# A change to a kernel

A Trainium2 kernel in Tile. Each change is traced through the code before it is run; then its result is given, and at the end why.

## The inputs

From the reference program:

~~~python
kernel_name = 'mk_prb_d1_jaxref_r4_f2f730'
~~~

The reference program's inputs, by name, type and shape:

~~~text
L0_attn_x: float32 [16, 512, 256]
L0_attn_Wq: float32 [256, 256]
L0_attn_Wk: float32 [256, 256]
L0_attn_Wv: float32 [256, 256]
L0_attn_Wo: float32 [256, 256]
L0_ffn_router_w: float32 [32, 256]
L0_ffn_router_bias: float32 [32]
L0_ffn_gate_w: float32 [32, 128, 256]
L0_ffn_up_w: float32 [32, 128, 256]
L0_ffn_down_w: float32 [32, 256, 128]
L0_ffn_sgate_w: float32 [512, 256]
L0_ffn_sup_w: float32 [512, 256]
L0_ffn_sdown_w: float32 [256, 512]
~~~

## The kernel

This version passes the check below. Parts that the changes do not touch are left out, as marked.

~~~python
from contextlib import ExitStack
import numpy as np
import concourse.bass as bass
import concourse.tile as tile
from concourse import mybir
from concourse._compat import with_exitstack
from concourse.ap import dram_disjoint_views
# ... lines 8 to 13 stand in the diff
ALU = mybir.AluOpType
AX = mybir.AxisListType
PSUM = bass.MemoryType.PSUM
DRAM = bass.MemoryType.DRAM
P = 128
B, S, D = 16, 512, 256
NT = S // P
T = B * NT
NH, DH, HP = 16, 16, 32
# ... lines 23 to 32 stand in the diff
LOWEST = -3e38
ROPE_BASE = 10000.0
LAG = 10
ROUNDS = B * 2 * 10
# ... lines 37 to 65 stand in the diff
    causal = const.tile([P, S], BF16, tag="causal", name="causal")
    nc.gpsimd.memset(causal, 0.0)
    nc.gpsimd.affine_select(
        out=causal[:, S - P :], in_=causal[:, S - P :], compare_op=ALU.is_ge, fill=MASKED, base=0,
        pattern=[[-1, P]], channel_multiplier=1,
    )
    junk = const.tile([P, S], BF16, tag="junk", name="junk")
    tri = const.tile([P, P], BF16, tag="tri", name="tri")
    ones = const.tile([P, P], BF16, tag="ones", name="ones")
    nc.gpsimd.memset(ones, 1.0)
    nc.gpsimd.affine_select(
        out=tri, in_=ones, compare_op=ALU.is_gt, fill=0.0, base=0,
        pattern=[[1, P]], channel_multiplier=-1,
# ... lines 79 to 85 left out
    sd_sb = const.tile([P, HS // P, D], F32, tag="sd", name="sd_sb")
    nc.scalar.dma_start(sg_sb, sg.rearrange("(c p) h -> p c h", p=P))
    nc.scalar.dma_start(su_sb, su.rearrange("(c p) h -> p c h", p=P))
    nc.scalar.dma_start(sd_sb, sd.rearrange("(c p) d -> p c d", p=P))
    wqkv_sb = const.tile([P, 2, 3 * D], F32, tag="wqkv", name="wqkv_sb")
    wo_sb = const.tile([P, 2, D], F32, tag="wo", name="wo_sb")
    rope_sb = const.tile([P, NT, 2, DH // 2], F32, tag="rope", name="rope_sb")
    nc.scalar.dma_start(wqkv_sb, wqkv.rearrange("(c p) e -> p c e", p=P))
# ... lines 94 to 130 stand in the diff
            for u, w in ((0, sg_sb), (1, su_sb)):
                for c in range(2):
                    nc.tensor.matmul(
                        ps[:, u, :], lhsT=w[:, c, m * P : (m + 1) * P], rhs=hold["xt"][:, c, :],
                        start=(c == 0), stop=(c == 1),
                    )
            glu(pool, hold["h"][:, m, :], ps, f"s{name}_{m}")
        def down():
            hold["py"] = bank([P, 2, D], f"psd_{name}")
            down_half(0)
        def down_half(il):
            for m in range(HS // P):
                nc.tensor.matmul(
# ... lines 144 to 174 stand in the diff
            if dn:
                out.append((1.7, dn[0]))
            if gu:
                out.append((1.7, gu[2]))
            if dn:
# ... lines 180 to 186 stand in the diff
    qk = [fixed.tile([P, 2 * NH, HP], F32, tag=f"qk{i}", name=f"qk{i}") for i in range(2)]
    va = [
        [fixed.tile([P, NH, HP], F32, tag=f"va{s}{i}", name=f"va{s}{i}") for i in range(NT)]
        for s in range(2)
    ]
    top = [
# ... lines 193 to 198 stand in the diff
            nc.gpsimd.memset(qk[i][:, NH:, DH : DH + 1], -1.0)
        for s in range(2):
            for i in range(NT):
                nc.gpsimd.memset(va[s][i], 0.0)
                nc.gpsimd.memset(va[s][i][:, :, DH : DH + 1], 1.0)
# ... lines 204 to 209 stand in the diff
        hot = big.tile([P, T, TOPK, E], BF16, tag="hot", name="hot")
        posr = big.tile([P, T, TOPK], F32, tag="posr", name="posr")
        cum = [big.tile([P, E], BF16, tag=f"cum{k}", name=f"cum{k}") for k in range(2)]
        nc.gpsimd.memset(cum[0], 0.0)
        power = big.tile([P, NT], F32, tag="power", name="power")
        nc.gpsimd.memset(power, -0.5)
        iota_e = big.tile([P, E], F32, tag="iota_e", name="iota_e")
        nc.gpsimd.iota(
# ... lines 218 to 243 stand in the diff
            for i in range(NT):
                nc.vector.bn_stats(bn[:, i, :], xin[b][:, i, :])
                nc.vector.bn_aggr(mv[:, i, :], bn[:, i, :])
            rs = work.tile([P, NT], F32, tag="rs", name=f"rs_{b}")
            nc.gpsimd.tensor_scalar_add(rs, mv[:, :, 1], EPS)
            nc.gpsimd.tensor_tensor(rs, rs, power, ALU.pow)
            xn = work.tile([P, NT, ROW], F32, tag="xn", name=f"xn_{b}", bufs=4)
            for i in range(NT):
                nc.gpsimd.tensor_scalar(
# ... lines 253 to 259 stand in the diff
            return xn
        def turn(b, xn):
            pool, tag = ((ps_q, "q"), (ps_k, "k"))[b % 2]
            pt = pool.tile([P, 2, S], F32, tag=tag, name=f"ptx_{b}")
            for c in range(2):
                for i in range(NT):
                    nc.tensor.transpose(
                        pt[:, c, i * P : (i + 1) * P], xn[:, i, c * P : (c + 1) * P], ident
                    )
            xts[b] = work.tile([P, 2, S], F32, tag="xt", name=f"xt_{b}")
# ... lines 270 to 276 stand in the diff
                    nc.tensor.matmul(
                        pl[i * E : (i + 1) * E, :], lhsT=rw_sb[:, c, :],
                        rhs=xts[b][:, c, i * P : (i + 1) * P],
                        start=(c == 0), stop=(c == 1), skip_group_check=True,
                    )
            lt = work.tile([P, P], F32, tag="lt", name=f"lt_{b}", bufs=2)
            nc.scalar.copy(lt, pl)
            logits[b] = lt
        def choose(b):
            ts = slice(b * NT, (b + 1) * NT)
# ... lines 287 to 305 left out
            wt = wts[b] = work.tile([P, NT, TOPK], F32, tag="wt", name=f"wt_{b}")
# ... lines 307 to 314 left out
            bf = before[b] = work.tile([P, NT, E], BF16, tag="before", name=f"before_{b}")
# ... lines 316 to 321 left out
        def rank(b):
            ts = slice(b * NT, (b + 1) * NT)
# ... lines 324 to 326 left out
            picked = work.tile([P, NT, TOPK, E], F32, tag="picked", name=f"picked_{b}", bufs=2)
            nc.vector.tensor_tensor(
                picked, hot[:, ts, :, :], pr.unsqueeze(2).to_broadcast([P, NT, TOPK, E]), ALU.mult
            )
            nc.vector.tensor_reduce(posr[:, ts, :], picked, AX.X, ALU.add)
            wt = wts.pop(b)
            ssum = work.tile([P, NT], F32, tag="ssum", name=f"ssum_{b}")
# ... lines 334 to 346 stand in the diff
            issue_stores()
            if it + 2 < B:
# ... lines 349 to 357 stand in the diff
                steps[b] = shared_steps(epool, b, 0, xts[b][:, :, : 2 * P], xin[b][:, 0:2, :])
                gu = steps[b][1]
            if it >= 3:
                dn = steps.pop(it - 3)[2]
            if gu:
                gu[0]()
            if 1 <= it < B + 1:
                turn(it - 1, xns[it - 1])
# ... lines 366 to 371 left out
            if 1 <= it < B + 1:
                route(it - 1)
            if gu:
                gu[2]()
            if 1 <= it < B + 1:
                choose(it - 1)
            if 2 <= it < B + 2:
                rank(it - 2)
# ... lines 380 to 402 stand in the diff
            iota_k.unsqueeze(1).to_broadcast([P, E, KMAX]),
            ALU.is_gt,
        )
        nblk = big.tile([P, E], F32, tag="nblk", name="nblk")
        nc.vector.tensor_reduce(nblk, over, AX.X, ALU.add)
        ends = [const.tile([P, E], F32, tag=f"ends{k}", name=f"ends{k}") for k in range(2)]
        nc.vector.tensor_copy(ends[0], nblk)
        end, nxt = ends
        step = 1
        while step < E:
            nc.vector.tensor_copy(nxt[:, :step], end[:, :step])
# ... lines 414 to 426 stand in the diff
            )
# ... lines 428 to 488 stand in the diff
            for c in range(BC):
                for dc in range(2):
                    nc.tensor.transpose(
                        pt[:, dc, c * P : (c + 1) * P], rows[:, c, dc * P : (dc + 1) * P], ident
                    )
            xt[n] = pool.tile([P, 2, BLK], F32, tag="xbt", name=f"xbt_{n}", bufs=3)
            nc.scalar.copy(xt[n], pt)
        def gate_up(n):
# ... lines 497 to 515 stand in the diff
            py = bank([P, BC, D], f"py_{n}")
# ... lines 517 to 523 stand in the diff
            yb = pool.tile([P, BC, D], F32, tag="yb", name=f"yb_{n}", bufs=3)
            weight = wrow.pop(n)
            for c in range(BC):
                nc.scalar.mul(yb[:, c, :], py[:, c, :], weight[:, c : c + 1])
            ybs[n] = yb
        def add_up(n):
            yb, rows = ybs.pop(n), xb.pop(n)
            for c in range(BC):
                nc.gpsimd.indirect_dma_start(
                    out=moe[c],
                    out_offset=bass.IndirectOffsetOnAxis(
                        ap=rows[:, c, ID_AT : ID_AT + 1].bitcast(I32), axis=0
                    ),
                    in_=yb[:, c, :], in_offset=None, compute_op=ALU.add,
                )
        def first(n):
            if n == -2:
                for k in range(3):
# ... lines 542 to 584 stand in the diff
                qts[b] = work.tile([P, NC, S], F32, tag="qt", name=f"qt_{b}")
            tok = slice(i * P, (i + 1) * P)
# ... lines 587 to 593 stand in the diff
            pq3 = pqk.rearrange("p (a e) -> p a e", e=half)
            tcos = work.tile([P, 4 * NH, half], F32, tag="tcos", name=f"tcos_{b}_{i}", bufs=1)
            tsin = work.tile([P, 4 * NH, half], F32, tag="tsin", name=f"tsin_{b}_{i}", bufs=1)
            for dst, s in ((tcos, 0), (tsin, 1)):
                nc.vector.tensor_tensor(
                    dst, pq3,
                    rope_sb[:, i, s, :].unsqueeze(1).to_broadcast([P, 4 * NH, half]),
                    ALU.mult,
# ... lines 602 to 604 left out
            nc.vector.tensor_tensor(
                qk[i % 2][:, :, :half], c4[:, :, 0, :], s4[:, :, 1, :], ALU.subtract
            )
            nc.vector.tensor_tensor(
                qk[i % 2][:, :, half:DH], c4[:, :, 1, :], s4[:, :, 0, :], ALU.add
            )
        def project_v(b, i):
            tok = slice(i * P, (i + 1) * P)
# ... lines 613 to 619 stand in the diff
        def turn(b, i, dst, h0):
            tok = slice(i * P, (i + 1) * P)
            pt = bank([P, NC, P], f"pt_{b}_{i}_{h0}")
            for c in range(NC):
# ... lines 624 to 629 left out
        def scores(r):
# ... lines 631 to 653 left out
            for n in range(max(len(job) for job in jobs)):
                for job in jobs:
                    if n < len(job):
                        dst, lhsT, rhs = job[n]
                        nc.tensor.matmul(dst, lhsT=lhsT, rhs=rhs, start=True, stop=True)
            if r < ROUNDS:
                for c, i, col in BLOCKS_Q[s // 2]:
                    n = (i + 1) * P
                    for h in range(2):
                        at = (g0 + h) * HP + DH
# ... lines 664 to 675 left out
        def cut():
            for pe, j in uncut:
                for _, _, col in BLOCKS_K[j]:
                    diag = pe[:, :, col : col + P]
                    nc.gpsimd.affine_select(
                        out=diag, in_=diag, compare_op=ALU.is_ge, fill=0.0, base=0,
                        pattern=[[0, 2], [1, P]], channel_multiplier=-1,
                    )
            uncut.clear()
        def maxima(b, p, c):
# ... lines 686 to 688 left out
            dst = qts[b][:, 2 * p + c, :]
            nc.vector.tensor_tensor(dst, dst, pt, ALU.add)
        pos_o = {}
        def values(b, p, c):
# ... lines 693 to 705 left out
        def normalized(b, p, c):
            oc = pos_o.pop((b, p, c))
            if c == 0:
                ots[b, p] = work.tile([P, NT, P], F32, tag="ot", name=f"ot_{b}_{p}")
# ... lines 710 to 715 left out
            nc.vector.tensor_tensor(
# ... lines 717 to 720 left out
                rs.unsqueeze(3).to_broadcast([P, NT, 4, DH]),
                ALU.mult,
            )
        def turned(b, p):
            ot = ots.pop((b, p))
            pt = bank([P, S], f"pto_{b}_{p}")
            for i in range(NT):
# ... lines 728 to 738 stand in the diff
                for c in range(2):
                    nc.tensor.matmul(
# ... lines 741 to 748 stand in the diff
        for b in range(B):
            for p in range(2):
# ... lines 751 to 763 stand in the diff
                    r = 20 * b + LAG + 1 + 2 * i
                    at(r, 1.75, lambda b=b, i=i: project(b + 1, i))
# ... lines 766 to 795 stand in the diff
            for cost, step in fill[:2]:
                step()
            del fill[:2]
# ... lines 799 to 836 stand in the diff
        bounds = {0: 0, R_MOE: 1, R_LAST: 2}
        ends = {0: R_MOE, 1: R_LAST, 2: ROUNDS + 6}
        for r in range(last):
            if r in bounds:
# ... lines 841 to 843 left out
                level = (sum(c for c, _ in state["fill"]) + sum(busy[r:until])) / (until - r)
# ... lines 845 to 849 left out
            owed = owed + level - busy[r] if r < ROUNDS + 6 else 1e9
            todo = list(events.get(r, []))
            while state["fill"] and owed > state["fill"][0][0] / 2:
                cost, step = state["fill"].pop(0)
                step()
                owed -= cost
                if todo:
# ... lines 857 to 866 stand in the diff
    import concourse.bacc as bacc
    from concourse.bass_utils import run_bass_kernel_spmd
    given = {k: np.asarray(v) for k, v in inputs.items()}
    def heads_first(name):
        return given[name].transpose(0, 2, 1).reshape(E, 2, P, H).transpose(0, 2, 1, 3).reshape(E, P, D)
    inv = (1.0 / ROPE_BASE ** (np.arange(0, DH, 2, dtype=np.float32) / DH)).astype(np.float32)
    angle = np.outer(np.arange(S, dtype=np.float32), inv)
    arrays = {
        "x": given["L0_attn_x"],
        "wqkv": np.concatenate([given[f"L0_attn_W{c}"].T for c in "qkv"], axis=1),
        "wo": given["L0_attn_Wo"].T,
        "rope": np.stack([np.cos(angle), np.sin(angle)], axis=1).astype(np.float32),
        "rw": given["L0_ffn_router_w"].T,
        "rb": given["L0_ffn_router_bias"],
        "wexp": np.concatenate(
            [
# ... lines 883 to 891 stand in the diff
    }
    arrays = {f"in_{k}": np.ascontiguousarray(v) for k, v in arrays.items()}
    nc = bacc.Bacc("TRN2", target_bir_lowering=False, num_devices=1)
    args = [
        nc.dram_tensor(k, v.shape, mybir.dt.from_np(v.dtype), kind="ExternalInput").ap()
# ... lines 897 to 902 left out
~~~

## The check

Each version is built for the chip and then run in the instruction-level simulator with its race detector on. The run must end, and the outputs must be finite and agree with the reference within bounds. A version can fail by a data race, a semaphore race, a deadlock, NaN or inf, wrong values, a read of memory that it has not written, or a refusal by the build. The simulator fills memory that was never written with NaN and refuses most reads of bytes that still belong to an earlier tile. Tile gives a tile its slot at its first write; tiles of one tag take their slots in the order in which the code first writes them, while other ready work may be reordered; a deadlock over slots is found when the kernel is built.

## Change 1, to the kernel above

~~~diff
--- before.py
+++ after.py
@@ -8,6 +8,7 @@
 from concourse.masks import make_identity
 F32 = mybir.dt.float32
 BF16 = mybir.dt.bfloat16
+F16 = mybir.dt.float16
 I32 = mybir.dt.int32
 U32 = mybir.dt.uint32
 AF = mybir.ActivationFunctionType
@@ -23,10 +24,12 @@
 NC = NH * HP // P
 E, H, TOPK = 32, 128, 4
 HS = H * TOPK
-BLK = 256
-BC = BLK // P
-NBLK = (B * S * TOPK + E * (BLK - 1)) // BLK
-KMAX = B * S // BLK
+HB = 128
+BLK, BC = 2 * HB, 2
+NBLK = -(-((B * S * TOPK + E * (HB - 1)) // HB) // 2)
+NJ = -(-NBLK // P)
+KMAX = B * S // HB
+XROWS = NBLK * BLK + E * HB
 NVIEWS = 8
 EPS = 1e-5
 MASKED = -1e30
@@ -37,29 +40,28 @@
 BLOCKS_Q = [[(0, 3, 0)], [(0, 2, 0), (0, 0, 384)], [(0, 1, 0), (1, 1, 256)], [(1, 3, 0)], [(1, 2, 0), (1, 0, 384)]]
 BLOCKS_K = [[(0, 0, 0)], [(0, 1, 0), (0, 3, 384)], [(0, 2, 0), (1, 2, 256)], [(1, 0, 0)], [(1, 1, 0), (1, 3, 384)]]
 PLACE_K = {(c, k): (j, col) for j, blocks in enumerate(BLOCKS_K) for c, k, col in blocks}
-SCATTER_EVERY = 7
-R_MOE = 114
-R_LAST = 298
-EARLY_SHARED = 28
-W_AT, E_AT, ID_AT, ROW = D, D + TOPK, D + 2 * TOPK, 272
+R_MOE = 110
+R_LAST = 290
+EARLY_SHARED = 26
+N_LATE = 2 * B - EARLY_SHARED
+W_AT, E_AT, ID_AT, ROW = D, D + TOPK, D + 2 * TOPK, D + 2 * TOPK + 1
 @with_exitstack
 def block_kernel(ctx: ExitStack, tc, x, wqkv, wo, rope, rw, rb, wexp, sg, su, sd, out):
     nc = tc.nc
     ctx.enter_context(tc.manual_schedule())
     const = ctx.enter_context(tc.tile_pool(name="const", bufs=1))
     dram = ctx.enter_context(tc.tile_pool(name="dram", bufs=1, space=DRAM))
-    xs = dram.tile([NBLK * BLK, ROW], F32, tag="xs", name="xs")
+    xs = dram.tile([XROWS, ROW], F32, tag="xs", name="xs")
     moe = [dram.tile([B * S + P, D], F32, tag=f"moe{c}", name=f"moe{c}") for c in range(BC)]
+    xt_d = dram.tile([B, P, 2, S], F32, tag="xt_d", name="xt_d")
     xn_d = dram.tile([B, P, NT, ROW], F32, tag="xn_d", name="xn_d")
-    xt_d = dram.tile([B, P, 2, S], F32, tag="xt_d", name="xt_d")
-    acc_d = dram.tile([B, 2, P, 2, D], F32, tag="acc_d", name="acc_d")
+    att_d = dram.tile([B, 2, P, 2, D], F32, tag="att_d", name="att_d")
     ps_q = ctx.enter_context(tc.tile_pool(name="ps_q", bufs=1, space=PSUM))
     ps_k = ctx.enter_context(tc.tile_pool(name="ps_k", bufs=1, space=PSUM))
     ps_o = ctx.enter_context(tc.tile_pool(name="ps_o", bufs=1, space=PSUM))
     psum = ctx.enter_context(tc.tile_pool(name="psum", bufs=3, space=PSUM))
     x_v = x.rearrange("b (i p) d -> b p i d", p=P)
     out_v = out.rearrange("b (i p) d -> b p i d", p=P)
-    xs_v = xs.rearrange("(n p c) d -> n p c d", p=P, c=BC)
     moe_v = [m[: B * S, :].rearrange("(b i p) d -> b p i d", b=B, p=P) for m in moe]
     ident = const.tile([P, P], F32, tag="ident", name="ident")
     make_identity(nc, ident)
@@ -94,37 +96,38 @@
     nc.scalar.dma_start(wo_sb, wo.rearrange("(c p) e -> p c e", p=P))
     nc.scalar.dma_start(rope_sb, rope.rearrange("(i p) s e -> p i s e", p=P))
     pos = const.tile([P, T, TOPK], I32, tag="pos", name="pos")
-    widx = const.tile([P, NBLK], I32, tag="widx", name="widx")
-    bexp = const.tile([P, NBLK], F32, tag="bexp", name="bexp")
+    gaps = const.tile([P, E], I32, tag="gaps", name="gaps")
+    where = const.tile([P, NJ, BC], I32, tag="where", name="where")
     def bank(shape, name):
         return psum.tile(shape, F32, tag="m", name=name)
-    added, open_sums, hooks, stores = {}, set(), {}, {}
-    def sum_so_far(b, i2):
-        while (b, i2) in open_sums:
-            hooks["go_on"]((b, i2))
-        open_sums.add((b, i2))
-        return acc_d[b, i2] if added.get((b, i2)) else x_v[b][:, 2 * i2 : 2 * i2 + 2, :]
-    def store_sum(b, i2, tile):
-        stores[b, i2] = tile
-    def issue_store(b, i2):
-        n = added[b, i2] = added.get((b, i2), 0) + 1
-        open_sums.discard((b, i2))
-        nc.sync.dma_start(
-            acc_d[b, i2] if n < 3 else out_v[b][:, 2 * i2 : 2 * i2 + 2, :], stores.pop((b, i2))
-        )
+    stores = []
+    def half(v, b, i2):
+        return v[b][:, 2 * i2 : 2 * i2 + 2, :]
     def issue_stores():
-        for key in list(stores):
-            issue_store(*key)
-    def shared_steps(pool, b, i2, xt=None, xr=None):
+        for dst, tile in stores:
+            nc.sync.dma_start(dst, tile)
+        stores.clear()
+    def load_sum(pool, user, b, i2, att=True):
+        parts = []
+        for k in range(BC + att):
+            tag = f"{user}{k}"
+            parts.append(
+                pool.tile([P, 2, D], F32, tag=tag, name=f"{tag}_{b}_{i2}", bufs=2 if k else 3)
+            )
+            nc.sync.dma_start(parts[k], half(moe_v[k], b, i2) if k < BC else att_d[b, i2])
+        return parts
+    def shared_steps(pool, b, i2, xt=None, xr=None, late=False):
         name = f"{b}_{i2}"
         hold = {"xt": xt, "xr": xr}
         def load():
             hold["xt"] = pool.tile([P, 2, 2 * P], F32, tag="sxt", name=f"sxt_{name}", bufs=3)
             nc.sync.dma_start(hold["xt"], xt_d[b][:, :, 2 * i2 * P : 2 * (i2 + 1) * P])
         def gate_up(m):
-            if m == 2 and hold["xr"] is None:
+            if m == 2 and late:
+                hold["parts"] = load_sum(pool, "late", b, i2)
+            elif m == 2 and hold["xr"] is None:
                 hold["xr"] = pool.tile([P, 2, D], F32, tag="sxr", name=f"sxr_{name}", bufs=3)
-                nc.sync.dma_start(hold["xr"], sum_so_far(b, i2))
+                nc.sync.dma_start(hold["xr"], half(x_v, b, i2))
             if m == 0:
                 hold["h"] = pool.tile([P, HS // P, 2 * P], F32, tag="hs", name=f"hs_{name}", bufs=2)
             ps = bank([P, 2, 2 * P], f"psgu_{name}_{m}")
@@ -144,31 +147,40 @@
                     hold["py"][:, il, :], lhsT=hold["h"][:, m, il * P : (il + 1) * P],
                     rhs=sd_sb[:, m, :], start=(m == 0), stop=(m == HS // P - 1),
                 )
+            if il == 0 and late:
+                hold["xr"], *parts = hold["parts"]
+                for part in parts:
+                    nc.vector.tensor_tensor(hold["xr"], hold["xr"], part, ALU.add)
             if il == 1:
                 nc.vector.tensor_tensor(hold["xr"], hold["xr"], hold["py"], ALU.add)
-                store_sum(b, i2, hold["xr"])
+                stores.append((half(out_v if late else moe_v[0], b, i2), hold["xr"]))
         return (
             load,
             [lambda m=m: gate_up(m) for m in range(HS // P)],
             [down, lambda: down_half(1)],
         )
     def glu(pool, dst, ps, name):
-        th = pool.tile([P, 2 * P], F32, tag="th", name=f"th_{name}", bufs=3)
+        th = pool.tile([P, 2 * P], F32, tag="th", name=f"th_{name}", bufs=2)
         nc.scalar.activation(th, ps[:, 0, :], AF.Tanh, scale=0.5)
-        gs = pool.tile([P, 2 * P], F32, tag="gs", name=f"gs_{name}", bufs=3)
+        gs = pool.tile([P, 2 * P], F32, tag="gs", name=f"gs_{name}", bufs=2)
         nc.vector.scalar_tensor_tensor(gs, th, 1.0, ps[:, 0, :], ALU.add, ALU.mult)
         nc.vector.scalar_tensor_tensor(dst, gs, 0.5, ps[:, 1, :], ALU.mult, ALU.mult)
-    def interleaved_shared(pool, halves):
-        made = [shared_steps(pool, *half) for half in halves]
-        out = []
+    def interleaved_shared(pool, halves, late=False):
+        made = [shared_steps(pool, b, i2, late=late) for b, i2 in halves]
+        out, first = [], []
+        def preload():
+            if not first:
+                first.append(True)
+                for m in range(min(2, len(made))):
+                    made[m][0]()
         for n in range(len(made) + 1):
             dn = made[n - 1][2] if n else []
             gu = made[n][1] if n < len(made) else []
             if gu:
                 def begin(n=n):
-                    for m in (0, 1) if n == 0 else (n + 1,):
-                        if m < len(made):
-                            made[m][0]()
+                    preload()
+                    if 0 < n < len(made) - 1:
+                        made[n + 1][0]()
                     made[n][1][0]()
                 out.append((1.7, begin))
                 out.append((1.7, gu[1]))
@@ -180,7 +192,7 @@
                 out.append((1.7, dn[1]))
             if gu:
                 out.append((1.7, gu[3]))
-        return out
+        return out, preload
     early = ctx.enter_context(ExitStack())
     epool = early.enter_context(tc.tile_pool(name="early", bufs=2, side="right"))
     fixed = ctx.enter_context(tc.tile_pool(name="afix", bufs=1))
@@ -193,6 +205,10 @@
         [fixed.tile([P, P], F32, tag=f"top{c}{i}", name=f"top{c}{i}") for i in range(NT)]
         for c in range(2)
     ]
+    axts = {}
+    def fetch(b):
+        axts[b] = fixed.tile([P, 2, S], F32, tag="axt", name=f"axt_{b}", bufs=1)
+        nc.sync.dma_start(axts[b], xt_d[b])
     def constant_parts():
         for i in range(2):
             nc.gpsimd.memset(qk[i], 0.0)
@@ -204,6 +220,33 @@
         for c in range(2):
             for i in range(NT):
                 nc.gpsimd.memset(top[c][i], 0.0)
+    ids = epool.tile([P, T + 1], I32, tag="ids", name="ids", bufs=1)
+    nc.gpsimd.iota(ids, pattern=[[P, T + 1]], base=0, channel_multiplier=1)
+    empty = epool.tile([P, ROW], F32, tag="empty", name="empty", bufs=1)
+    nc.vector.memset(empty, 0.0)
+    nc.gpsimd.tensor_copy(empty[:, ID_AT : ID_AT + 1].bitcast(I32), ids[:, T : T + 1])
+    none = epool.tile([P, 4 * D], F32, tag="none", name="none", bufs=1)
+    nc.vector.memset(none, 0.0)
+    views = dram_disjoint_views(xs, NVIEWS)
+    xns, waiting = {}, []
+    def reload(b):
+        xns[b] = epool.tile([P, NT, ROW], F32, tag="rows", name=f"rows_{b}", bufs=3)
+        nc.sync.dma_start(xns[b], xn_d[b])
+        waiting.extend(
+            (i * TOPK + j, pos[:, b * NT + i, j : j + 1], xns[b][:, i, :])
+            for i in range(NT) for j in range(TOPK)
+        )
+    def scatter(most):
+        for _ in range(min(most, len(waiting))):
+            n, index, row = waiting.pop(0)
+            nc.gpsimd.indirect_dma_start(
+                out=views[n % NVIEWS],
+                out_offset=bass.IndirectOffsetOnAxis(ap=index, axis=0),
+                in_=row,
+                in_offset=None,
+            )
+    def scatter_empty():
+        waiting.extend((e, gaps[:, e : e + 1], empty) for e in range(E))
     with ExitStack() as phase:
         big = phase.enter_context(tc.tile_pool(name="route", bufs=1))
         work = phase.enter_context(tc.tile_pool(name="lnwork", bufs=3))
@@ -218,26 +261,10 @@
             iota_e, pattern=[[1, E]], base=0, channel_multiplier=0,
             allow_small_or_imprecise_dtypes=True,
         )
-        ids = big.tile([P, T + 1], I32, tag="ids", name="ids")
-        nc.gpsimd.iota(ids, pattern=[[P, T + 1]], base=0, channel_multiplier=1)
-        empty = big.tile([P, 2, BC, ROW], F32, tag="empty", name="empty")
-        nc.vector.memset(empty, 0.0)
-        nc.gpsimd.tensor_copy(
-            empty[:, :, :, ID_AT].bitcast(I32),
-            ids[:, T : T + 1].unsqueeze(2).to_broadcast([P, 2, BC]),
-        )
-        zeros = list(range(0, NBLK, 2))
         xin, xts, chosen, before = {}, {}, {}, {}
         def load(b):
             xin[b] = work.tile([P, NT, D], F32, tag="xin", name=f"xin_{b}", bufs=6)
             nc.sync.dma_start(xin[b], x_v[b])
-        def clear(b):
-            for n in zeros[b * len(zeros) // B : (b + 1) * len(zeros) // B]:
-                m = min(2, NBLK - n)
-                nc.sync.dma_start(
-                    xs_v[n : n + m].rearrange("n p c d -> p n (c d)"),
-                    empty[:, :m].rearrange("p n c d -> p n (c d)"),
-                )
         def norm(b):
             bn = work.tile([P, NT, 6], F32, tag="bn", name=f"bn_{b}")
             mv = work.tile([P, NT, 2], F32, tag="mv", name=f"mv_{b}")
@@ -253,7 +280,6 @@
                     xn[:, i, :D], xin[b][:, i, :], mv[:, i, 0:1], rs[:, i : i + 1],
                     ALU.subtract, ALU.mult,
                 )
-            nc.gpsimd.memset(xn[:, :, ID_AT + 1 :], 0.0)
             nc.gpsimd.tensor_copy(
                 xn[:, :, ID_AT].bitcast(I32), ids[:, b * NT : (b + 1) * NT]
             )
@@ -270,7 +296,6 @@
             nc.scalar.copy(xts[b], pt)
             nc.scalar.dma_start(xt_d[b], xts[b])
         def route(b):
-            ts = slice(b * NT, (b + 1) * NT)
             pl = bank([P, P], f"pl_{b}")
             for c in range(2):
                 for i in range(NT):
@@ -334,13 +359,14 @@
             nc.vector.tensor_reduce(ssum, wt, AX.X, ALU.add)
             nc.vector.tensor_scalar_max(ssum, ssum, 1e-12)
             nc.vector.reciprocal(ssum, ssum)
-            xn = xns.pop(b)
             nc.vector.tensor_tensor(
-                xn[:, :, W_AT : W_AT + TOPK], wt,
+                xns[b][:, :, W_AT : W_AT + TOPK], wt,
                 ssum.unsqueeze(2).to_broadcast([P, NT, TOPK]), ALU.mult,
             )
-            nc.sync.dma_start(xn_d[b], xn)
-        xns, steps, logits, top8s, wts = {}, {}, {}, {}, {}
+            nc.sync.dma_start(xn_d[b], xns.pop(b))
+        steps, logits, top8s, wts = {}, {}, {}, {}
+        halves = [(b, 1) for b in [*range(N_LATE, B), *range(N_LATE)]]
+        fill, preload = interleaved_shared(epool, halves[:-N_LATE])
         for b in range(2):
             load(b)
         for it in range(B + 3):
@@ -349,9 +375,16 @@
                 load(it + 2)
             if it < B:
                 xns[it] = norm(it)
-                clear(it)
+                if it < N_LATE:
+                    nc.sync.dma_start(half(moe_v[0], it, 1), xin[it][:, 2:4, :])
             if it == B:
                 constant_parts()
+            if it == B + 1:
+                preload()
+                fetch(0)
+            if it == 1:
+                for n in range(T * TOPK, NBLK * BC):
+                    nc.sync.dma_start(xs[n * HB : (n + 1) * HB, :], empty)
             gu, dn = [], []
             if 2 <= it < B + 2:
                 b = it - 2
@@ -380,23 +413,18 @@
             if gu:
                 gu[3]()
         issue_stores()
-        n1 = EARLY_SHARED - B
-        halves = [(b, 1) for b in [*range(B - n1, B), *range(B - n1)]]
-        fill = interleaved_shared(epool, halves[:n1])
-        def fill_in(n):
-            for _, step in fill[:n]:
-                step()
-            del fill[:n]
+        for b in range(2):
+            reload(b)
         pc = bank([P, E], "pc")
         nc.tensor.matmul(pc, lhsT=ones, rhs=cum[B % 2], start=True, stop=True)
         total = big.tile([P, E], F32, tag="total", name="total")
         nc.vector.tensor_copy(total, pc)
         iota_k = big.tile([P, KMAX], F32, tag="iota_k", name="iota_k")
         nc.gpsimd.iota(
-            iota_k, pattern=[[BLK, KMAX]], base=0, channel_multiplier=0,
+            iota_k, pattern=[[HB, KMAX]], base=0, channel_multiplier=0,
             allow_small_or_imprecise_dtypes=True,
         )
-        over = big.tile([P, E, KMAX], F32, tag="over", name="over")
+        over = big.tile([P, E, KMAX], BF16, tag="over", name="over")
         nc.vector.tensor_tensor(
             over,
             total.unsqueeze(2).to_broadcast([P, E, KMAX]),
@@ -414,13 +442,15 @@
             nc.vector.tensor_tensor(nxt[:, step:], end[:, step:], end[:, : E - step], ALU.add)
             end, nxt = nxt, end
             step *= 2
-        first = big.tile([P, E], BF16, tag="first", name="first")
+        first = big.tile([P, E], F16, tag="first", name="first")
         nc.vector.tensor_tensor(first, end, nblk, ALU.subtract)
         q = T // 4
         for k in range(4):
-            fill_in(2)
+            for _, step in fill[:2]:
+                step()
+            del fill[:2]
             ts = slice(k * q, (k + 1) * q)
-            fp = work.tile([P, q * TOPK, E], BF16, tag="fp", name=f"fp{k}", bufs=1)
+            fp = work.tile([P, q * TOPK, E], F32, tag="fp", name=f"fp{k}", bufs=1)
             nc.vector.tensor_tensor(
                 fp, hot[:, ts, :, :].rearrange("p t j e -> p (t j) e"),
                 first.unsqueeze(1).to_broadcast([P, q * TOPK, E]), ALU.mult,
@@ -428,61 +458,72 @@
             fb = work.tile([P, q * TOPK], F32, tag="fb", name=f"fb{k}", bufs=2)
             nc.vector.tensor_reduce(fb, fp, AX.X, ALU.add)
             nc.vector.scalar_tensor_tensor(
-                fb, fb, float(BLK), posr[:, ts, :].rearrange("p t j -> p (t j)"),
+                fb, fb, float(HB), posr[:, ts, :].rearrange("p t j -> p (t j)"),
                 ALU.mult, ALU.add,
             )
             nc.vector.tensor_copy(pos[:, ts, :].rearrange("p t j -> p (t j)"), fb)
-    def block_experts():
-        iota_b = epool.tile([P, NBLK], F32, tag="iota_b", name="iota_b", bufs=1)
-        nc.gpsimd.iota(
-            iota_b, pattern=[[1, NBLK]], base=0, channel_multiplier=0,
-            allow_small_or_imprecise_dtypes=True,
-        )
-        iota_p = epool.tile([P, 1], F32, tag="iota_p", name="iota_p", bufs=1)
-        nc.gpsimd.iota(
-            iota_p, pattern=[[0, 1]], base=0, channel_multiplier=1,
-            allow_small_or_imprecise_dtypes=True,
-        )
-        third = NBLK // 3
-        def part(k):
-            bs = slice(k * third, (k + 1) * third)
-            past = epool.tile([P, third, E], F32, tag="past", name=f"past{k}", bufs=1)
+        nc.vector.scalar_tensor_tensor(total, first, float(HB), total, ALU.mult, ALU.add)
+        tokens_end = const.tile([P, E], F32, tag="tokens_end", name="tokens_end")
+        nc.vector.tensor_copy(tokens_end, total)
+    def block_tables():
+        def made(shape, name):
+            return epool.tile(shape, F32, tag=name, name=name, bufs=1)
+        iota_h, iota_r, iota_n = made([P, NJ * BC], "iota_h"), made([P, E], "iota_r"), made([P, 1], "iota_n")
+        for dst, pattern, base, k in (
+            (iota_h, [[BC * P, NJ], [1, BC]], 0, BC),
+            (iota_r, [[HB, E]], NBLK * BLK, 1),
+            (iota_n, [[0, 1]], -HB, 1),
+        ):
+            nc.gpsimd.iota(
+                dst.rearrange("p (j c) -> p j c", c=BC) if dst is iota_h else dst,
+                pattern=pattern, base=base, channel_multiplier=k,
+                allow_small_or_imprecise_dtypes=True,
+            )
+        def empty_rows():
+            at, is_empty = made([P, E], "at"), made([P, E], "is_empty")
+            nc.vector.tensor_scalar(at, end, float(HB), iota_n, ALU.mult, ALU.add)
+            nc.vector.tensor_tensor(is_empty, at, tokens_end, ALU.is_ge)
+            nc.vector.tensor_tensor(at, at, iota_r, ALU.subtract)
+            nc.vector.tensor_tensor(at, at, is_empty, ALU.mult)
+            nc.vector.tensor_tensor(at, at, iota_r, ALU.add)
+            nc.vector.tensor_copy(gaps, at)
+        def experts():
+            past = made([P, NJ * BC, E], "past")
             nc.vector.tensor_tensor(
                 past,
-                end.unsqueeze(1).to_broadcast([P, third, E]),
-                iota_b[:, bs].unsqueeze(2).to_broadcast([P, third, E]),
+                end.unsqueeze(1).to_broadcast([P, NJ * BC, E]),
+                iota_h.unsqueeze(2).to_broadcast([P, NJ * BC, E]),
                 ALU.is_le,
             )
-            nc.vector.tensor_reduce(bexp[:, bs], past, AX.X, ALU.add)
-        def result():
-            nc.vector.tensor_scalar_min(bexp, bexp, float(E - 1))
-            at = epool.tile([P, NBLK], F32, tag="at", name="at", bufs=1)
-            nc.vector.tensor_scalar(at, bexp, float(P), iota_p, ALU.mult, ALU.add)
-            nc.vector.tensor_copy(widx, at)
-        none = epool.tile([P, 4 * D], F32, tag="none", name="none", bufs=1)
-        nc.vector.memset(none, 0.0)
-        def clear(n):
-            for m in moe:
-                nc.sync.dma_start(
-                    m[n * 4 * P : min((n + 1) * 4 * P, B * S + P), :].rearrange(
-                        "(p r) d -> p (r d)", p=P
-                    ),
-                    none[:, : min(4, T + 1 - 4 * n) * D],
-                )
-        return (
-            [lambda k=k: part(k) for k in range(3)] + [result]
-            + [lambda n=n: clear(n) for n in range((T + 4) // 4)]
+            exp_h = made([P, NJ * BC], "exp_h")
+            nc.vector.tensor_reduce(exp_h, past, AX.X, ALU.add)
+            nc.vector.tensor_scalar_min(exp_h, exp_h, float(E - 1))
+            nc.vector.tensor_copy(where.rearrange("p j c -> p (j c)"), exp_h)
+        return [empty_rows, experts]
+    def on_sync(ap, most):
+        _, values = nc.values_load_multi_w_load_instructions(
+            ap, engines=[mybir.EngineType.SP], min_val=0, max_val=most,
+            skip_runtime_bounds_check_because="a count cut to the last expert's number",
+        )
+        return values
+    def clear(n):
+        m = moe[1] if n < T // 4 else moe[n - T // 4]
+        n = min(n, T // 4)
+        nc.sync.dma_start(
+            m[n * 4 * P : (n + 1) * 4 * P, :].rearrange("(p r) d -> p (r d)", p=P)
+            if n < T // 4 else m[T * P :, :],
+            none[:, : 4 * D if n < T // 4 else D],
         )
     def expert_steps(pool):
         w, xb, xt, ht, wrow, ybs = {}, {}, {}, {}, {}, {}
         def fetch(n):
-            w[n] = pool.tile([P, 3 * D], F32, tag="w", name=f"w_{n}", bufs=5)
-            nc.gpsimd.indirect_dma_start(
-                out=w[n], out_offset=None, in_=wexp,
-                in_offset=bass.IndirectOffsetOnAxis(ap=widx[:, n : n + 1], axis=0),
-            )
+            w[n] = pool.tile([P, BC, 3 * D + 1], F32, tag="w", name=f"w_{n}", bufs=5)
             xb[n] = pool.tile([P, BC, ROW], F32, tag="xb", name=f"xb_{n}", bufs=7)
-            nc.sync.dma_start(xb[n], xs_v[n])
+            for c, e in enumerate(on_sync(where[n % P : n % P + 1, n // P, :], E - 1)):
+                nc.sync.dma_start(w[n][:, c, :], wexp[bass.ds(e * P, P), :])
+            nc.sync.dma_start(
+                xb[n], xs[n * BLK : (n + 1) * BLK, :].rearrange("(c p) d -> p c d", p=P)
+            )
         def turned(n):
             pt = bank([P, 2, BLK], f"pxt_{n}")
             rows = xb[n]
@@ -497,19 +538,22 @@
             pg = bank([P, 2, BLK], f"pg_{n}")
             rows = xt.pop(n)
             for u in range(2):
-                for dc in range(2):
-                    at = (2 * u + dc) * H
-                    nc.tensor.matmul(
-                        pg[:, u, :], lhsT=w[n][:, at : at + H], rhs=rows[:, dc, :],
-                        start=(dc == 0), stop=(dc == 1),
-                    )
+                for c in range(BC):
+                    for dc in range(2):
+                        at = (2 * u + dc) * H
+                        nc.tensor.matmul(
+                            pg[:, u, c * HB : (c + 1) * HB], lhsT=w[n][:, c, at : at + H],
+                            rhs=rows[:, dc, c * HB : (c + 1) * HB],
+                            start=(dc == 0), stop=(dc == 1),
+                        )
             ht[n] = pool.tile([P, BLK], F32, tag="ht", name=f"ht_{n}", bufs=3)
             glu(pool, ht[n], pg, f"e{n}")
             four = pool.tile([P, BC, TOPK], F32, tag="four", name=f"four_{n}", bufs=2)
-            nc.vector.scalar_tensor_tensor(
-                four, xb[n][:, :, E_AT : E_AT + TOPK], bexp[:, n : n + 1],
-                xb[n][:, :, W_AT : W_AT + TOPK], ALU.is_equal, ALU.mult,
-            )
+            for c in range(BC):
+                nc.vector.scalar_tensor_tensor(
+                    four[:, c, :], xb[n][:, c, E_AT : E_AT + TOPK], w[n][:, c, 3 * D :],
+                    xb[n][:, c, W_AT : W_AT + TOPK], ALU.is_equal, ALU.mult,
+                )
             wrow[n] = pool.tile([P, BC], F32, tag="wrow", name=f"wrow_{n}", bufs=3)
             nc.vector.tensor_reduce(wrow[n], four, AX.X, ALU.add)
         def down(n):
@@ -517,7 +561,7 @@
             h = ht.pop(n)
             for c in range(BC):
                 nc.tensor.matmul(
-                    py[:, c, :], lhsT=h[:, c * P : (c + 1) * P], rhs=w[n][:, 2 * D :],
+                    py[:, c, :], lhsT=h[:, c * P : (c + 1) * P], rhs=w[n][:, c, 2 * D : 3 * D],
                     start=True, stop=True,
                 )
             w.pop(n)
@@ -542,43 +586,36 @@
                     fetch(k)
             elif 0 <= n + 3 < NBLK and n >= 0:
                 fetch(n + 3)
-            if 0 <= n - 2 < NBLK:
-                add_up(n - 2)
+            if 0 <= n - 3 < NBLK:
+                add_up(n - 3)
             if 0 <= n < NBLK:
                 gate_up(n)
         out = []
-        for n in range(-2, NBLK + 2):
+        for n in range(-2, NBLK + 3):
             out.append((1.75 if 0 <= n < NBLK else 0.0, lambda n=n: first(n)))
             if 0 <= n + 2 < NBLK:
                 out.append((0.45, lambda n=n: turned(n + 2)))
             if 0 <= n - 1 < NBLK:
                 out.append((0.9, lambda n=n: down(n - 1)))
         return out
-    def combine_steps(pool):
+    def combine_steps(pool, halves):
         held = {}
         def load(b, i2):
-            held[b, i2] = [
-                pool.tile([P, 2, D], F32, tag=f"c{k}", name=f"c{k}_{b}_{i2}", bufs=4)
-                for k in range(1 + BC)
-            ]
-            nc.sync.dma_start(held[b, i2][0], sum_so_far(b, i2))
-            for c in range(BC):
-                nc.sync.dma_start(held[b, i2][1 + c], moe_v[c][b][:, 2 * i2 : 2 * i2 + 2, :])
+            held[b, i2] = load_sum(pool, "sum", b, i2)
         def add(b, i2):
             xr, *parts = held.pop((b, i2))
             for part in parts:
                 nc.vector.tensor_tensor(xr, xr, part, ALU.add)
-            store_sum(b, i2, xr)
-        return [
-            (load if k == 0 else add, (b, i2))
-            for b in [*range(4, B - 2), *range(4), B - 2, B - 1] for i2 in range(2) for k in range(2)
-        ]
+            stores.append((half(out_v, b, i2), xr))
+        def step(n):
+            if n < len(halves):
+                load(*halves[n])
+            if n:
+                add(*halves[n - 1])
+        return [lambda n=n: step(n) for n in range(len(halves) + 1)]
     with ExitStack() as phase:
         work = phase.enter_context(tc.tile_pool(name="awork", bufs=2))
-        xts, kts, qts, ots, oTs, pes, xrs = {}, {}, {}, {}, {}, {}, {}
-        def fetch(b):
-            xts[b] = fixed.tile([P, 2, S], F32, tag="axt", name=f"axt_{b}", bufs=1)
-            nc.sync.dma_start(xts[b], xt_d[b])
+        kts, qts, ots, oTs, pes, xrs = {}, {}, {}, {}, {}, {}
         def project(b, i):
             if i == 0:
                 kts[b] = work.tile([P, NC, S], F32, tag="kt", name=f"kt_{b}")
@@ -587,7 +624,7 @@
             pqk = bank([P, 2 * D], f"pqk_{b}_{i}")
             for c in range(2):
                 nc.tensor.matmul(
-                    pqk, lhsT=xts[b][:, c, tok], rhs=wqkv_sb[:, c, : 2 * D],
+                    pqk, lhsT=axts[b][:, c, tok], rhs=wqkv_sb[:, c, : 2 * D],
                     start=(c == 0), stop=(c == 1),
                 )
             half = DH // 2
@@ -613,7 +650,7 @@
             pv = bank([P, D], f"pv_{b}_{i}")
             for c in range(2):
                 nc.tensor.matmul(
-                    pv, lhsT=xts[b][:, c, tok], rhs=wqkv_sb[:, c, 2 * D :],
+                    pv, lhsT=axts[b][:, c, tok], rhs=wqkv_sb[:, c, 2 * D :],
                     start=(c == 0), stop=(c == 1),
                 )
             nc.scalar.copy(va[b % 2][i][:, :, :DH], pv.rearrange("p (h e) -> p h e", e=DH))
@@ -728,11 +765,10 @@
                 nc.tensor.transpose(pt[:, i * P : (i + 1) * P], ot[:, i, :], ident)
             oTs[b, p] = work.tile([P, S], F32, tag="oT", name=f"oT_{b}_{p}", bufs=3)
             nc.scalar.copy(oTs[b, p], pt)
+        DIRECT = -(-(R_LAST + 3 - LAG - 21) // 20)
         def before_finish(b, i2):
-            xrs[b, i2] = work.tile([P, 2, D], F32, tag="xr", name=f"xr_{b}_{i2}")
-            nc.sync.dma_start(xrs[b, i2], sum_so_far(b, i2))
+            xrs[b, i2] = load_sum(state["tiles"], "last", b, i2, att=False)
         def finish(b, i2):
-            xr = xrs.pop((b, i2))
             pa = bank([P, 2, D], f"pa_{b}_{i2}")
             for il in range(2):
                 i = 2 * i2 + il
@@ -741,8 +777,15 @@
                         pa[:, il, :], lhsT=oTs[b, c][:, i * P : (i + 1) * P], rhs=wo_sb[:, c, :],
                         start=(c == 0), stop=(c == 1),
                     )
-            nc.vector.tensor_tensor(xr, xr, pa, ALU.add)
-            store_sum(b, i2, xr)
+            if b < DIRECT:
+                xr = work.tile([P, 2, D], F32, tag="xr", name=f"xr_{b}_{i2}")
+                nc.scalar.copy(xr, pa)
+                stores.append((att_d[b, i2], xr))
+            else:
+                xr, other = xrs.pop((b, i2))
+                nc.vector.tensor_tensor(xr, xr, other, ALU.add)
+                nc.vector.tensor_tensor(xr, xr, pa, ALU.add)
+                stores.append((half(out_v, b, i2), xr))
         events = {}
         def at(r, cost, step):
             events.setdefault(r, []).append((cost, step))
@@ -751,13 +794,14 @@
                 r = 20 * b + 10 * p
                 at(r + 7, 0.45, lambda b=b, p=p: maxima(b, p, 0))
                 at(r + 11, 0.45, lambda b=b, p=p: maxima(b, p, 1))
-                for c, rv in ((0, r + LAG + 6), (1, r + LAG + 10)):
+                for c, rv in ((0, r + LAG + 7), (1, r + LAG + 11)):
                     at(rv, 2.3, lambda b=b, p=p, c=c: values(b, p, c))
                     at(rv + 1, 0.45, lambda b=b, p=p, c=c: normalized(b, p, c))
-                at(r + LAG + 12, 0.45, lambda b=b, p=p: turned(b, p))
+                at(r + LAG + 13, 0.45, lambda b=b, p=p: turned(b, p))
             for i2 in range(2):
-                at(20 * b + LAG + 21 + i2, 0.0, lambda b=b, i2=i2: before_finish(b, i2))
-                at(20 * b + LAG + 23 + i2, 1.75, lambda b=b, i2=i2: finish(b, i2))
+                if b >= DIRECT:
+                    at(20 * b + LAG + 21 + i2, 0.0, lambda b=b, i2=i2: before_finish(b, i2))
+                at(20 * b + LAG + 24 + i2, 1.75, lambda b=b, i2=i2: finish(b, i2))
             if b + 1 < B:
                 at(20 * b + 7, 0.0, lambda b=b: fetch(b + 1))
                 for i in range(NT):
@@ -766,30 +810,19 @@
                     at(r, 0.9, lambda b=b, i=i: project_v(b + 1, i))
                     at(r + 1, 0.45, lambda b=b, i=i: turn(b + 1, i, qts, 0))
                     at(r + 1, 0.45, lambda b=b, i=i: turn(b + 1, i, kts, NH))
-        for k, step in enumerate(block_experts()):
-            at(2 * k + 1 if k < 4 else 5 * k - 10, 0.0, step)
-        views = dram_disjoint_views(xs, NVIEWS)
-        def scatter(b, part):
-            if part == 0:
-                rows[b] = epool.tile([P, NT, ROW], F32, tag="rows", name=f"rows_{b}", bufs=3)
-                nc.gpsimd.dma_start(rows[b], xn_d[b])
-                return
-            i = part - 1
-            for j in range(TOPK):
-                t = b * NT + i
-                nc.gpsimd.indirect_dma_start(
-                    out=views[(t * TOPK + j) % NVIEWS],
-                    out_offset=bass.IndirectOffsetOnAxis(ap=pos[:, t, j : j + 1], axis=0),
-                    in_=rows[b][:, i, :],
-                    in_offset=None,
-                )
-        rows = {}
-        for b in range(B):
-            at(max(0, SCATTER_EVERY * (b - 1)), 0.0, lambda b=b: scatter(b, 0))
-            for i in range(NT):
-                at(SCATTER_EVERY * b + i * SCATTER_EVERY // NT, 0.0, lambda b=b, i=i: scatter(b, i + 1))
-        fetch(0)
-        done = 0
+        for k, step in enumerate(block_tables()):
+            at(1 + k, 0.0, step)
+        for n in range(T // 4 + 2):
+            at(6 + 2 * n, 0.0, lambda n=n: clear(n))
+        rows_in_all = B * NT * TOPK + E
+        for b in range(2, B):
+            at((b - 2) * (R_MOE - 2) * TOPK * NT // rows_in_all, 0.0, lambda b=b: reload(b))
+        at(R_MOE - 2 - R_MOE // 6, 0.0, scatter_empty)
+        gone = 0
+        for r in range(R_MOE - 2):
+            n = (r + 1) * rows_in_all // (R_MOE - 2) - gone
+            at(r, 0.0, lambda n=n: scatter(n))
+            gone += n
         for i in range(NT):
             project(0, i)
             project_v(0, i)
@@ -799,38 +832,26 @@
             turn(0, i, qts, 0)
             turn(0, i, kts, NH)
         state = {"stage": 0, "fill": fill, "pool": None, "combine": []}
-        half_way = []
-        def combine():
-            ready = list(half_way)
-            half_way.clear()
-            if state["combine"] and state["combine"][0][1] not in open_sums:
-                load, key = state["combine"].pop(0)
-                load(*key)
-                half_way.append(state["combine"].pop(0))
-            for add, key in ready:
-                add(*key)
-        def go_on(key):
-            if key in stores:
-                issue_store(*key)
-            elif any(k == key for _, k in half_way) or not state["fill"]:
-                combine()
-            else:
-                state["fill"].pop(0)[1]()
-        hooks["go_on"] = go_on
         def begin(stage):
             for _, step in state["fill"]:
                 step()
             issue_stores()
+            if stage == 1:
+                scatter(len(waiting))
             (early if stage == 1 else state["pool"]).close()
             state["pool"] = ExitStack()
             pool = state["pool"].enter_context(
                 tc.tile_pool(name=f"fill{stage}", bufs=2, side="right")
             )
+            state["tiles"] = pool
             if stage == 1:
                 state["fill"] = expert_steps(pool)
             else:
-                state["fill"] = interleaved_shared(pool, halves[n1:])
-                state["combine"] = combine_steps(pool)
+                state["fill"], _ = interleaved_shared(pool, halves[-N_LATE:], late=True)
+                state["combine"] = combine_steps(
+                    pool,
+                    [(b, i2) for b in range(DIRECT) for i2 in range(2) if (b, i2) not in halves[-N_LATE:]],
+                )
             state["stage"] = stage
         last = ROUNDS + LAG + 16
         busy = [sum(c for c, _ in events.get(r, [])) + 1.3 * (r < ROUNDS + LAG) for r in range(last)]
@@ -857,10 +878,10 @@
                     todo.pop(0)[1]()
             for _, step in todo:
                 step()
-            if state["stage"] == 2:
-                for _ in range(2 if r < ROUNDS + LAG else 2 * B):
-                    combine()
-                    issue_stores()
+            if state["combine"] and (r - R_LAST) % 2 == 0:
+                state["combine"].pop(0)()
+        for step in state["combine"]:
+            step()
         issue_stores()
         state["pool"].close()
 def kernel(**inputs):
@@ -883,9 +904,10 @@
                 heads_first("L0_ffn_gate_w"),
                 heads_first("L0_ffn_up_w"),
                 given["L0_ffn_down_w"].transpose(0, 2, 1),
+                np.broadcast_to(np.arange(E, dtype=np.float32)[:, None, None], (E, P, 1)),
             ],
             axis=2,
-        ).reshape(E * P, 3 * D),
+        ).reshape(E * P, 3 * D + 1),
         "sg": given["L0_ffn_sgate_w"].T,
         "su": given["L0_ffn_sup_w"].T,
         "sd": given["L0_ffn_sdown_w"].T,
~~~

### Trace

1. Hunks in order.
 - Constants: HB=128, BLK=256, NBLK, NJ, KMAX, XROWS, R_MOE, R_LAST, N_LATE, ROW=265.
 - DRAM: `xs` gains rows, `acc_d` becomes `att_d`. `gaps` and `where` replace `widx` and `bexp`.
 - `stores` is a list; `load_sum` reads `moe_v` and `att_d`; shared steps gain `late`. `th`/`gs` go to 2 slots.
 - `fetch`, `ids`, `empty`, `none`, `views`, `reload`, `scatter` move ahead of the route phase; zeroing of `xs` shrinks to 32 DMAs.
 - `first` is F16, `fp` F32, `over` BF16; `tokens_end` is new. `block_tables` replaces `block_experts`.
 - Expert weights come by register-addressed SP DMAs, per half block; `add_up` is one step later.
 - Combine is single-pass; `values`, `normalized`, `turned`, `finish` move one round later. `wexp` gains a column.

2. Sizes. (32768+32·127)//128 = 287, so NBLK=144, 288 half blocks and 36864 rows; XROWS = 36864+4096 = 40960. Does every row of `xs` that is read get written? Half blocks used number at least 32768/128 = 256 and at most 287. `for n in range(T * TOPK, NBLK * BC)` writes 256..287 with `empty` [128,265]. Any unused half block is therefore in the zeroed range.

3. Padding inside an expert's last half block. `at = end*128 - 128 + p`, `is_empty = at >= tokens_end`, with tokens_end = first·128+total. For total=130, first=4: end=6, at=640..767, tokens_end=642, so 642..767 get empty rows. For total=128 all of `at` lies below tokens_end and the target becomes `iota_r` = 36864+128e+p, below 40960. For total=0 at expert 0, at is -128..-1, not >= 0, again `iota_r`. No index is negative and all rows are distinct. Values stay far below 2^24 in fp32. Closed.

4. Precision. `first` reaches at most 287; F16 holds that exactly, where BF16 would not. `fp` is F32, so the reduction is exact. KMAX=64 thresholds 0..8064 give ceil(8192/128)=64 at the maximum. `over` holds 0/1. Correct.

5. Row contents. The removed memset covered columns after ID_AT; ROW now ends at ID_AT+1, so those columns are gone. Weights are written by `rank` and ids by `norm`; the E_AT write is in left-out lines, in columns the diff does not move. `empty` has weight 0 and id 8192+p, unique within a half block, as the accumulating scatter needs by the Trainium skill's DMA page. A token chooses an expert once, so real ids are unique too.

6. Order between the zeroing writes and the scatters. `views = dram_disjoint_views(xs, NVIEWS)` is now made before `nc.sync.dma_start(xs[...], empty)`. Half blocks 256..286 can be written by both. Does a view's write wait for a parent's earlier write? The helper's code is not printed. Expert reads through the parent `xs` follow writes through the views in both versions, so parent and view accesses are likely related after creation. The mirrored relation is likely but not shown: a remaining risk.

7. Scatter pacing. 256+32 = 288 scatters over 108 rounds. `reload(b)` lands at 6(b-2). At r=6, 16 are gone, all of rows_0, so rows_3 finds its slot with bufs=3. At r=78, 208 are gone, rows_12 is finished and rows_15 takes its slot. Reload is registered ahead of scatter in a round. `scatter_empty` at r=90, after `gaps` at r=1, leaves 48 for 18 rounds, 48 slots. `begin(1)` drains the rest before closing `early`. Closed.

8. `where`. iota_h at (p,j,c) = 256j+c+2p; block n=128j+p gives 2n+c. For n=143: partition 15, j=1, values 286 and 287. Reads are `[1,2]` on SP, after the vector copy at r=2. The count is cut to 31, so `bass.ds(e*P, P)` ends at row 4096 of 4096. Each w slice is [128,769] on both sides. How registers for 288 values are allocated is builder behaviour not shown; each value is used at once by its DMA.

9. Expert loop slots. fetch(n+3) reuses xb slot n-4, whose `add_up(n-4)` was issued in step n-1: seven slots exactly. w slot n-2 was released by `down(n-2)` in step n-1. yb_{n-1} reuses n-4, already added. The tail to n=146 runs add_up(143). First trip: n=-2 fetches 0,1,2; n=0 fetches 3. No cycle.

10. PSUM. `pg` is 2 KiB, one bank. Groups (u,c) open and close in sequence, so a later start clears only bits of finished groups and, by the Trainium skill's PSUM page, leaves data. The scalar `w[n][:, c, 3 * D :]` is [P,1] fp32, column 768, filled from `np.arange(E)`. Legal.

11. The sums. Early shared stores cover (b,0) for all b and (6..15,1), 26 halves, each x plus shared into `moe[0]`. (0..5,1) gets x from `xin[it][:, 2:4, :]`. `clear` n=0..15 covers moe[1]; 16 and 17 the spare 128 rows of each. Late halves are exactly (0..5,1). Outputs: 6 late, 22 combined, 4 last, 32 in all. Each adds moe0, moe1 and attention once.

12. DIRECT = ceil(262/20) = 14. `before_finish` for b=14 is at 311, after stage 2 opens at 290. att_d[13,1] is produced at 295 and loaded at r=332. Combine has 23 steps, r=290..334, all inside last=346. Slots: load n reuses sum0 slot n-3; the store of n-3 needs issuing between rounds. Printed loop lines no longer show that call; it may stand in left-out lines of the loop, as stages 0 and 1 of the old code also needed it for two `xr` slots.

13. Later `values`. c=0 scores end at r+LAG+5, values now +7; c=1 end at +9, values +11. Normalized +8/+12, turned +13, second pair at 20b+LAG+23, finish +24: still in order. One more exponent tile is live, about 8. Its slot count is in left-out lines, so this cannot be closed either way.

14. Space in stage 1. w 30760, xb 14840, xbt 6144, ht 3072, yb 6144, th/gs 4096, four 64, wrow 24: 65144 bytes. Constants about 25.7 KB, fixed 32768, printed awork 51200. That leaves about 38 KB for the exponent tiles and the `awork` tiles of the left-out lines. Total not formable. Early pool and route phase shrink: `empty` was 4352, `past` 6784, against `fp` +4096.

15. Early calls. `preload` and `fetch(0)` at it=17 read xt_d[6], [7], [0], written before. `begin` loads made[n+1] only for 0<n<len-1, so none twice. sxt has 3 slots.

16. Weighing. No printed line yields a fault. The riskiest new access is the zeroing of half blocks 256..287 against the view scatters, supported by the parent/view relation that the expert reads already need. Unseen slot counts and stage-1 space remain. The forecast is a pass with moderate confidence.

Verdict before the run: it passes the check (chance of passing: 69 in 100).

### Result

The version passed the check. It also gave the right result on a Trainium2 chip.

## Why change 1 passed

A near version deadlocked:

~~~text
DeadlockException: Deadlock detected!
Tile rows_6_3619 (needed by I-3620, InstDMACopy from kernel.py::234) is waiting for a slot of tag 'rows' of pool 'early' (bufs=3); all of that tag's slots are held by rows_3_2943, rows_4_3144, rows_5_3410.
If the tiles on a line above must be live at the same time, raise bufs= for their tag or give some of them another tag.
  line 922, in kernel: with tile.TileContext(nc) as tc:
~~~

From that version to this one:

~~~diff
--- before.py
+++ after.py
@@ -813,5 +813,4 @@
         for k, step in enumerate(block_tables()):
             at(1 + k, 0.0, step)
-        at(2, 0.0, scatter_empty)
         for n in range(T // 4 + 2):
             at(6 + 2 * n, 0.0, lambda n=n: clear(n))
@@ -819,4 +818,5 @@
         for b in range(2, B):
             at((b - 2) * (R_MOE - 2) * TOPK * NT // rows_in_all, 0.0, lambda b=b: reload(b))
+        at(R_MOE - 2 - R_MOE // 6, 0.0, scatter_empty)
         gone = 0
         for r in range(R_MOE - 2):
~~~

The place that could most easily break is the `rows` tag: `bufs=3`, one FIFO `waiting`, and reloads at fixed rounds. `reload(b)` runs at round 6(b-2). By then 16(b-2) entries have been scattered, since 288 entries are spread over 108 rounds. With only rows in the queue, those are exactly the entries of rows_0 to rows_(b-3), so the oldest slot is free with no entry to spare.

`at(R_MOE - 2 - R_MOE // 6, 0.0, scatter_empty)` keeps this true. It appends the 32 empty entries at round 90, after the last reload at round 78, so they sit at positions 256 to 287.

The near version called `scatter_empty` at round 2. The queue then held rows_0 to rows_2, so the empties took positions 48 to 79 and rows_3 took 80 to 95. At round 24, `reload(6)` came after 64 entries, 16 of them empties. None of rows_3's entries had been issued, and they came later in the code. rows_3, rows_4 and rows_5 held all three slots, exactly as the message lists while rows_6 waits.

The rule is that a tile's slot is freed only after its readers. The message names the tiles that hold the slots; the counts come from the code.

The trace in hindsight. The forecast was right. Step 7 decided it: 16 entries gone at r=6, 208 at r=78, 48 left at r=90, all confirmed on recount. It did not say that the margin is zero or that the late place of `scatter_empty` provides it, and step 16 named another access as the riskiest.



Steps 6, 8, 12, 13 and 14 rested on left-out lines or unseen builder behaviour: view dependencies, registers, store calls and exponent-tile space. The pass settles that the kernel builds, fits and reports no race. The right result on the chip is a separate observation.

To carry over. Under `manual_schedule()`, when fillers join a FIFO whose entries free a fixed number of tile slots, count the entries issued before each reload, and check that every reader of the tile being replaced comes before that reload.
